# A change to a kernel

A Trainium2 kernel in raw Bass. Each change is traced through the code before it is run; then its result is given, and at the end why.

## The inputs

The reference program's inputs, by name, type and shape:

~~~text
x: float32 [3125, 256]
src: int32 [53125]
dst: int32 [53125]
edge_attr_4: float32 [53125, 4]
edge_attr_8: float32 [53125, 8]
node_vec1: float32 [3125, 1]
L0_gnn_W_sc0: float32 [64, 64]
L0_gnn_W_sc1: float32 [64, 64]
L0_gnn_W_lin1_0: float32 [64, 64]
L0_gnn_W_lin1_1: float32 [64, 64]
L0_gnn_fc_w0: float32 [8, 64]
L0_gnn_fc_w1: float32 [64, 256]
L0_gnn_W_lin2_0: float32 [128, 64]
L0_gnn_W_lin2_1: float32 [128, 64]
L0_ffn_gamma: float32 [256]
L0_ffn_beta: float32 [256]
L0_ffn_Wr: float32 [256, 8]
L0_ffn_br: float32 [8]
L0_ffn_W1: float32 [8, 256, 512]
L0_ffn_b1: float32 [8, 512]
L0_ffn_W2: float32 [8, 512, 256]
L0_ffn_b2: float32 [8, 256]
L1_gnn_W1: float32 [256, 256]
L1_gnn_a_src1: float32 [4, 64]
L1_gnn_a_dst1: float32 [4, 64]
L1_gnn_b1: float32 [256]
L1_gnn_W2: float32 [256, 256]
L1_gnn_a_src2: float32 [4, 64]
L1_gnn_a_dst2: float32 [4, 64]
L1_gnn_b2: float32 [256]
L1_gnn_W3: float32 [256, 256]
L1_gnn_a_src3: float32 [4, 64]
L1_gnn_a_dst3: float32 [4, 64]
L1_gnn_b3: float32 [256]
L1_ffn_W_gat: float32 [256, 16]
L1_ffn_att_src: float32 [4, 4]
L1_ffn_att_dst: float32 [4, 4]
L1_ffn_b_gat: float32 [16]
L1_ffn_ln_gamma: float32 [16]
L1_ffn_ln_beta: float32 [16]
L1_ffn_W1: float32 [4, 256, 512]
L1_ffn_b1: float32 [4, 512]
L1_ffn_W2: float32 [4, 512, 256]
L1_ffn_b2: float32 [4, 256]
L1_ffn_edge_index: int32 [2, 32768]
~~~

## The kernel

This version passes the check below. Parts that the changes do not touch are left out, as marked.

~~~python
import numpy as np
from contextlib import ExitStack
from collections import namedtuple
import concourse.bass as bass
from concourse import mybir
F32 = mybir.dt.float32
BF16 = mybir.dt.bfloat16
I32 = mybir.dt.int32
ALU = mybir.AluOpType
ACT = mybir.ActivationFunctionType
AX = mybir.AxisListType
ds = bass.ds
P = 128
N = 3125
D = 256
NB = -(-N // P)
NPAD = NB * P
SORT_G = 3
G = 4
LAG = 2
RING = 4
# ... lines 22 to 25 left out
def edge_plan(edges, width):
    step = 2 * SORT_G
    tiles = -(-(-(-edges // P)) // step) * step
# ... lines 29 to 32 left out
def serial(eng, sem, base=0):
    n = [0]
    def step(ins):
        ins.then_inc(sem, 1)
        n[0] += 1
        eng.wait_ge(sem, base + n[0])
    return step
def load_blocks(eng, regs, ap):
    eng.load(regs, ap)
    return [eng.snap(r, min_val=0, max_val=NB - 1) for r in regs]
class Scope:
# ... lines 44 to 53 left out
    def sb(self, name, shape, dt=F32):
        return self.ctx.enter_context(self.nc.sbuf_tensor(f"{self.name}_{name}", shape, dt))
    def ps(self, name, shape, dt=F32):
        return self.ctx.enter_context(self.nc.psum_tensor(f"{self.name}_{name}", shape, dt))
    def sem(self, name):
        self.used.append(self.nc.alloc_semaphore(f"{self.name}_{name}"))
        return self.used[-1]
    def sems(self, name, n):
        return [self.sem(f"{name}{i}") for i in range(n)]
def make_constants(nc, S):
    c = Constants(
        ident=S.sb("ident", [P, P]), ident_b=S.sb("ident_b", [P, P], BF16),
# ... lines 66 to 68 left out
    with Scope(nc, "const") as L:
        ramp_i = L.sb("ramp_i", [P, P], I32)
        part_i = L.sb("part_i", [P, 1], I32)
        made = L.sem("made")
# ... lines 73 to 91 left out
def sort_edges(nc, C, plan, tag, src, dst, attr, sorted_dram, block_of):
    T, KT, W, g = plan.tiles, plan.out, plan.width, SORT_G
    H = NB + 1
    with Scope(nc, f"sort{tag}") as L:
# ... lines 96 to 103 left out
        low = L.sb("low", [P, T], BF16)
        rec = L.sb("rec", [P, T * W])
        rec3 = rec[:, :].rearrange("p (t w) -> p t w", w=W)
# ... lines 107 to 177 left out
        with Scope(nc, f"base{tag}") as B:
# ... lines 179 to 189 left out
            bchain, tiles_made, roomy, excl, cmp, summed = (
# ... lines 191 to 233 left out
        oh2, blkT_made, blkT_copied, rows_made, snapped, counted, looked, added, placed, rec_ready, gate = (
# ... lines 235 to 237 left out
        n_it = T // (2 * g)
        with nc.Block() as block:
            @block.vector
            def _(dve):
                dve.sem_inc(placed, 1)
                with dve.Fori(0, n_it) as i:
                    for s in range(2):
# ... lines 245 to 255 left out
                        for q in range(g):
                            dve.wait_ge(looked, u * g + 2 * g)
                            last = nc.vector.scalar_tensor_tensor(
# ... lines 259 to 267 left out
            def _(act):
                with act.Fori(0, n_it) as i:
                    for s in range(2):
# ... lines 271 to 273 left out
                        nc.scalar.activation(rec_out[s][:, :], rec[:, ds(t * W, g * W)], ACT.Copy).then_inc(rec_ready, 1)
                        act.wait_ge(blkT_made, u + 1)
                        act.wait_ge(looked, u * g)
                        nc.scalar.activation(blkT[s][0:H, :], blkT_ps[s][0:H, 0:g * P], ACT.Copy).then_inc(blkT_copied, 1)
                        for q in range(g):
                            act.wait_ge(counted, u * g + q + g)
                            nc.scalar.activation(snap[s][0:H, q * P:(q + 1) * P], hist_ps[0:H, 0:P],
                                                 ACT.Copy).then_inc(snapped, 1)
            @block.tensor
            def _(pe):
                nc.tensor.matmul(hist_ps[0:H, 0:P], C.ident[0:H, 0:H], first[0:H, :],
                                 start=True, stop=False, skip_group_check=True).then_inc(counted, g)
                pe.sem_inc(looked, g)
# ... lines 287 to 315 left out
            def _(pool):
                with pool.Fori(0, n_it) as i:
                    for s in range(2):
                        u = i * 2 + s
                        pool.wait_ge(placed, u + 2)
                        nc.gpsimd.sem_inc(gate, 1)
                        pool.wait_ge(rec_ready, u + 1)
                        nc.gpsimd.sem_inc(gate, 1)
# ... lines 324 to 327 left out
                for s in range(2):
                    pool.wait_ge(sent[s], n_it * 16 * g)
def loads(eng, sem, pairs):
    for dst, src in pairs:
        eng.dma_start(dst, src).then_inc(sem, 16)
    return 16 * len(pairs)
class Edges:
    def __init__(self, S, tag, plan):
        KT, R = plan.out, plan.rows
        self.plan = plan
        self.src = S.sb(f"{tag}src", [P, KT], I32)
        self.low = S.sb(f"{tag}low", [P, KT])
# ... lines 340 to 349 left out
        self.rec3 = None
def prepare_edges(nc, C, E, tag, rec_dram, rec):
    KT, W, R = E.plan.out, E.plan.width, E.plan.rows
    E.rec3 = rec[:, :].rearrange("p (k w) -> p k w", w=W)
    with Scope(nc, f"prep{tag}") as L:
# ... lines 355 to 362 left out
        got, chain, turned, copied, ended = (L.sem(n) for n in ("got", "chain", "turned", "copied", "ended"))
        with nc.Block() as block:
            @block.sync
            def _(sp):
                by_tile = rec_dram.rearrange("(k r) w -> r k w", r=P)
                for k in range(0, KT, 8 * G):
                    n = min(8 * G, KT - k)
                    sp.dma_start(E.rec3[:, k:k + n, :], by_tile[:, k:k + n, :]).then_inc(got, 16)
            @block.tensor
            def _(pe):
                pe.wait_ge(got, 16 * -(-KT // (8 * G)))
                for q in range(G):
                    mm = nc.tensor.transpose(dst_ps[0:R, q * P:(q + 1) * P], E.rec3[:, q::G, 1], C.ident[:, :])
                mm.then_inc(turned, 1)
                pe.wait_ge(copied, 1)
                nc.tensor.transpose(ends_ps[0:4, 0:R], dst_s[0:R, 0:1].to_broadcast([R, 4]), C.ident[0:R, 0:R])
                nc.tensor.transpose(ends_ps[0:4, R:2 * R], dst_s[0:R, 511:512].to_broadcast([R, 4]),
                                    C.ident[0:R, 0:R]).then_inc(ended, 1)
            @block.vector
            def _(dve):
                link = serial(dve, chain)
                dve.wait_ge(got, 16 * -(-KT // (8 * G)))
# ... lines 385 to 392 left out
                link(nc.vector.tensor_copy(E.low[:, :], b_i[:, :]))
                link(nc.vector.tensor_scalar(b_f[:, :], E.rec3[:, :, 1], 0.0, 1024.0, ALU.min, ALU.mult))
                link(nc.vector.tensor_tensor(E.low[:, :], E.low[:, :], b_f[:, :], ALU.add))
                link(nc.vector.tensor_copy(E.low_b[:, :], E.low[:, :]))
                dve.wait_ge(turned, 1)
# ... lines 398 to 421 left out
def layer_norm(nc, tag, src, dst, width=D, eps=1e-5, scale=None, shift=None):
    with Scope(nc, f"ln{tag}") as L:
# ... lines 424 to 427 left out
        counted, var_ready, root, chain, normed = (
            L.sem(n) for n in ("counted", "var_ready", "root", "chain", "normed"))
        s6 = stats[:, :].rearrange("p (b t) -> p b t", t=6)
        with nc.Block() as block:
            @block.vector
            def _(dve):
                link = serial(dve, chain)
                with dve.Fori(0, NB) as b:
                    nc.vector.bn_stats(stats[:, ds(b * 6, 6)], src[:, ds(b * width, width)]).then_inc(counted, 1)
# ... lines 437 to 447 left out
                with dve.Fori(0, NB) as b:
                    nc.vector.tensor_scalar(dst[:, ds(b * width, width)], src[:, ds(b * width, width)],
                                            mean[:, ds(b, 1)], dev[:, ds(b, 1)],
                                            ALU.subtract, ALU.mult).then_inc(normed, 1)
                if scale is not None:
                    dve.wait_ge(normed, NB)
                    d3 = dst[:, :].rearrange("p (b d) -> p b d", d=width)
                    link(nc.vector.tensor_tensor(d3, d3, scale.unsqueeze(1).to_broadcast([P, NB, width]), ALU.mult))
                    link(nc.vector.tensor_tensor(d3, d3, shift.unsqueeze(1).to_broadcast([P, NB, width]), ALU.add))
            @block.scalar
            def _(act):
                act.wait_ge(var_ready, 1)
                nc.scalar.activation(dev[:, :], dev[:, :], ACT.Sqrt).then_inc(root, 1)
MUL = 64
def equivariant_layer(nc, C, S, a, E, block_of, x, table):
    KT = E.plan.out
# ... lines 464 to 470 stand in the diff
            w = M.sb("w", [MUL, 4 * MUL])
            xs = M.sb("xs", [P, D])
            xT = M.sb("xT", [MUL, 4 * P])
            row = [M.sb(f"row{s}", [P, D]) for s in range(2)]
            xT_ps = M.ps("xT_ps", [P, 512])
            o_ps = M.ps("o_ps", [P, 512])
            gate, ld, zed, split, turned, copied, made, owned, rowed, chain = (
                M.sem(n) for n in ("gate", "ld", "zed", "split", "turned", "copied", "made", "owned", "rowed", "chain"))
            stored = M.sems("stored", 2)
            with nc.Block() as block:
                @block.sync
                def _(sp):
                    loads(sp, ld, [(w[:, 0:64], a["L0_gnn_W_sc0"]), (w[:, 64:128], a["L0_gnn_W_lin1_0"]),
                                   (w[:, 128:192], a["L0_gnn_W_sc1"]), (w[:, 192:256], a["L0_gnn_W_lin1_1"]),
                                   (z[:, :], a["node_vec1"])])
                @block.vector
                def _(dve):
                    link = serial(dve, chain)
                    dve.wait_ge(ld, 80)
                    w3 = w[:, :].rearrange("p (g k v) -> p g k v", g=2, k=2)
                    link(nc.vector.tensor_scalar(w3[:, :, 0, :], w3[:, :, 0, :], float(np.float32(np.sin(np.pi / 8))),
                                                 None, ALU.mult))
                    nc.vector.tensor_scalar(z8[:, :], z[:, :], MUL ** -0.5, None, ALU.mult).then_inc(zed, 1)
                    dve.wait_ge(zed, 1)
# ... lines 495 to 502 stand in the diff
                    with dve.Fori(0, NB // 2) as i:
                        node(i * 2, 0, i * 2, i * 16)
                        node(i * 2 + 1, 1, i * 2 + 1, i * 16)
                    node(NB - 1, 0, NB - 1, 16 * (NB // 2))
                @block.scalar
                def _(act):
                    with act.Fori(0, NB) as b:
                        act.wait_ge(turned, b)
                        xb = xn[:, ds(b * D, D)]
                        nc.scalar.activation(xs[:, 0:MUL], xb[:, 0:MUL], ACT.Copy)
                        nc.scalar.activation(xs[:, MUL:D].rearrange("p (c u) -> p u c", c=3),
                                             xb[:, MUL:D].rearrange("p (u c) -> p u c", c=3), ACT.Copy).then_inc(split, 1)
                        act.wait_ge(turned, b + 1)
                        act.wait_ge(made, b)
                        nc.scalar.activation(xT[:, :], xT_ps[0:MUL, :], ACT.Copy).then_inc(copied, 1)
                @block.tensor
                def _(pe):
                    pe.wait_ge(ld, 80)
                    pe.wait_ge(zed, 1)
                    with pe.Fori(0, NB) as b:
                        pe.wait_ge(split, b + 1)
                        pe.wait_ge(copied, b)
                        pe.sem_inc(gate, 1)
                        for j in range(4):
                            mm = nc.tensor.transpose(xT_ps[0:MUL, j * P:(j + 1) * P], xs[:, j * MUL:(j + 1) * MUL],
                                                     C.ident[:, :])
                        mm.then_inc(turned, 1)
                        pe.wait_ge(copied, b + 1)
                        pe.wait_ge(rowed, b)
                        for j in range(4):
                            k = 0 if j == 0 else 2 * MUL
                            mm = nc.tensor.matmul(o_ps[:, j * P:(j + 1) * P], xT[:, j * P:(j + 1) * P],
                                                  w[:, k:k + 2 * MUL], start=True, stop=True)
                        mm.then_inc(made, 1)
                @block.gpsimd
                def _(pool):
                    def store(b, s, n):
                        pool.wait_ge(rowed, n + 1)
                        nc.gpsimd.dma_start(table[ds(b * P, P), 0:D], row[s][:, :]).then_inc(stored[s], 16)
                    with pool.Fori(0, NB // 2) as i:
                        store(i * 2, 0, i * 2)
                        store(i * 2 + 1, 1, i * 2 + 1)
                    store(NB - 1, 0, NB - 1)
                    pool.wait_ge(stored[0], 16 * (NB // 2 + 1))
                    pool.wait_ge(stored[1], 16 * (NB // 2))
# ... lines 548 to 560 stand in the diff
            hid_ps = M.ps("hid_ps", [P, 512])
            w_ps = [M.ps(f"w_ps{s}", [P, 1024]) for s in range(2)]
            sum_ps = [M.ps(f"sum_ps{s}", [P, 512]) for s in range(2)]
            ld, ready, chain, idxed, attred, turned, copied, hidden, silued, weighted = (
                M.sem(n) for n in ("ld", "ready", "chain", "idxed", "attred", "turned", "copied", "hidden", "silued",
# ... lines 566 to 588 stand in the diff
                                    got[s][:, t * D:(t + 1) * D], None, table[:, 0:D],
# ... lines 590 to 688 stand in the diff
                                    nc.tensor.matmul(o[:, (5 + c) * MUL:(6 + c) * MUL], lhs[1 + c], m[:, 4 * MUL:5 * MUL],
                                                     start=False, stop=False)
# ... lines 691 to 705 stand in the diff
                    w0, w1 = a["L0_gnn_W_lin2_0"], a["L0_gnn_W_lin2_1"]
                    loads(sp, ld, [(w2[0:64, 0:64], w0[64:128, :]), (w2[64:128, 0:64], w0[0:64, :]),
                                   (w2[0:64, 64:128], w1[64:128, :]), (w2[64:128, 64:128], w1[0:64, :])])
                @block.vector
                def _(dve):
                    dve.wait_ge(ld, 64)
                    k = float(np.float32(np.cos(np.pi / 8))) / np.sqrt(16.0) / np.sqrt(2.0 * MUL)
# ... lines 713 to 727 stand in the diff
                        act.wait_ge(turned, b)
                        sums = acc[:, ds(b * 512, 512)]
                        nc.scalar.activation(y[:, 0:2 * MUL], sums[:, 0:2 * MUL], ACT.Copy)
                        for g in range(2):
                            last = nc.scalar.activation(
                                y[:, 2 * MUL:].rearrange("p (c g u) -> p c g u", g=2, c=3)[:, :, g, :],
                                sums[:, (2 + 3 * g) * MUL:(5 + 3 * g) * MUL].rearrange("p (c u) -> p c u", c=3), ACT.Copy)
                        last.then_inc(taken, 1)
                        act.wait_ge(turned, b + 1)
                        act.wait_ge(made, b)
                        nc.scalar.activation(yT[:, :], yT_ps[:, :], ACT.Copy).then_inc(copied, 1)
                @block.tensor
                def _(pe):
                    pe.wait_ge(ready, 1)
                    pe.wait_ge(ld, 64)
                    with pe.Fori(0, NB) as b:
                        pe.wait_ge(taken, b + 1)
                        pe.wait_ge(copied, b)
                        for j in range(4):
                            mm = nc.tensor.transpose(yT_ps[:, j * P:(j + 1) * P], y[:, j * P:(j + 1) * P], C.ident[:, :])
                        mm.then_inc(turned, 1)
                        pe.wait_ge(copied, b + 1)
                        pe.wait_ge(mixed_s, b)
                        for j in range(4):
                            mm = nc.tensor.matmul(o_ps[:, j * MUL:(j + 1) * MUL], yT[:, j * P:(j + 1) * P],
                                                  w2[:, 0:MUL] if j == 0 else w2[:, MUL:], start=True, stop=True)
                        mm.then_inc(made, 1)
def broadcast_rows(ap):
    return ap.partition_broadcast(P)
def gating(nc, tag, logits, gates, n):
    with Scope(nc, f"gate{tag}") as L:
# ... lines 759 to 764 left out
        chain, expd, ready, ramped = L.sem("chain"), L.sem("expd"), L.sem("ready"), L.sem("ramped")
# ... lines 766 to 768 left out
        with nc.Block() as block:
# ... lines 770 to 774 left out
            def _(dve):
# ... lines 776 to 778 left out
                link(nc.vector.tensor_tensor(e3, ramp[:, :].unsqueeze(1).to_broadcast([P, n, n]),
                                             ramp[:, :].unsqueeze(2).to_broadcast([P, n, n]), ALU.is_lt))
                link(nc.vector.tensor_reduce(top[:, :], l3, AX.X, ALU.max))
                nc.vector.tensor_tensor(g3, l3, top[:, :].unsqueeze(2).to_broadcast([P, NB, n]),
                                        ALU.subtract).then_inc(ready, 1)
                for e in range(n):
                    for out, op in ((above, ALU.is_gt), (ties, ALU.is_equal)):
                        last = nc.vector.tensor_tensor(
                            out[:, :].rearrange("p (b e f) -> p b e f", e=n, f=n)[:, :, e, :], l3,
                            l3[:, :, e:e + 1].to_broadcast([P, NB, n]), op)
                link(last)
                t3 = ties[:, :].rearrange("p (b k) -> p b k", b=NB)
                link(nc.vector.tensor_tensor(t3, t3, early[:, :].unsqueeze(1).to_broadcast([P, NB, n * n]), ALU.mult))
# ... lines 792 to 799 left out
            def _(act):
                act.wait_ge(ready, 1)
                nc.scalar.activation(gates[:, :], gates[:, :], ACT.Exp).then_inc(expd, 1)
HID = 512
def experts(nc, C, tag, xn, x, n, a, w1, b1, w2, b2, wr=None, br=None, gates=None):
    KD, KH = D // P, HID // P
    with Scope(nc, f"moe{tag}") as L:
# ... lines 807 to 811 left out
        with Scope(nc, f"moet{tag}") as M:
            block_in = M.sb("block_in", [P, D])
            turned = M.sb("turned", [P, D])
# ... lines 815 to 818 left out
            ld, taken, flipped, copied, kept, routed, logged = (
                M.sem(s) for s in ("ld", "taken", "flipped", "copied", "kept", "routed", "logged"))
            with nc.Block() as block:
# ... lines 822 to 827 left out
                def _(act):
                    with act.Fori(0, NB) as b:
                        act.wait_ge(flipped, b)
                        nc.scalar.activation(block_in[:, :], xn[:, ds(b * D, D)], ACT.Copy).then_inc(taken, 1)
# ... lines 832 to 834 left out
                        nc.scalar.activation(turned[:, :], t_ps[:, 0:D], ACT.Copy).then_inc(copied, 1)
                @block.vector
                def _(dve):
                    with dve.Fori(0, NB) as b:
                        dve.wait_ge(copied, b + 1)
                        nc.vector.tensor_copy(xnT3[:, :, ds(b * P, P)],
                                              turned[:, :].rearrange("p (k n) -> p k n", k=KD)).then_inc(kept, 1)
# ... lines 842 to 846 left out
                def _(pe):
                    if wr is not None:
                        pe.wait_ge(ld, 16 * (KD + 1))
                    with pe.Fori(0, NB) as b:
                        pe.wait_ge(taken, b + 1)
# ... lines 852 to 862 left out
                        else:
                            pe.sem_inc(routed, 1)
        if wr is not None:
            gating(nc, tag, logits, gates, n)
        with Scope(nc, f"moeb{tag}") as M:
# ... lines 868 to 871 left out
            o_ps = M.ps("o_ps", [P, 512])
            ld, gate, taken, flipped, copied, made, added = (
                M.sem(s) for s in ("ld", "gate", "taken", "flipped", "copied", "made", "added"))
            with nc.Block() as block:
# ... lines 876 to 879 left out
                def _(act):
                    with act.Fori(0, NB) as b:
                        act.wait_ge(flipped, b)
                        nc.scalar.activation(g_in[:, :], gates[:, ds(b * n, n)], ACT.Copy).then_inc(taken, 1)
                        act.wait_ge(flipped, b + 1)
                        act.wait_ge(made, b)
                        nc.scalar.activation(gT[:, :], t_ps[0:n, 0:P], ACT.Copy).then_inc(copied, 1)
                @block.vector
                def _(dve):
                    with dve.Fori(0, NB) as b:
                        dve.wait_ge(made, b + 1)
                        xb = x[:, ds(b * D, D)]
                        nc.vector.tensor_tensor(xb, xb, o_ps[:, 0:D], ALU.add).then_inc(added, 1)
                @block.tensor
                def _(pe):
                    pe.wait_ge(ld, 16)
                    with pe.Fori(0, NB) as b:
                        pe.wait_ge(taken, b + 1)
                        pe.wait_ge(copied, b)
                        pe.sem_inc(gate, 1)
                        nc.tensor.transpose(t_ps[0:n, 0:P], g_in[:, :], C.ident[:, :]).then_inc(flipped, 1)
                        pe.wait_ge(copied, b + 1)
                        pe.wait_ge(added, b)
                        pe.sem_inc(gate, 1)
                        nc.tensor.matmul(o_ps[:, 0:D], gT[:, :], b2_s[:, :], start=True, stop=True).then_inc(made, 1)
        BG = 5
        NG = BG * P
        groups = NB // BG
        half = NG // 2
        with Scope(nc, f"moee{tag}") as M:
# ... lines 910 to 915 left out
            gelued, up, down, added, done = (
                M.sem(s) for s in ("gelued", "up", "down", "added", "done"))
            ld = M.sems("ld", 2)
            per = groups * KH * 2
            with nc.Block() as block:
# ... lines 921 to 988 left out
                def _(dve):
                    dve.sem_inc(added, 1)
                    with dve.Fori(0, n // 2) as i:
                        for s in range(2):
                            for b in range(NB):
# ... lines 994 to 997 left out
                                xb = x[:, b * D:(b + 1) * D]
# ... lines 999 to 1001 left out
def turned_one_hots(nc, C, tag, E, columns, out_dram):
    KT = E.plan.out
    with Scope(nc, f"oht{tag}") as L:
# ... lines 1005 to 1008 left out
        n_it = KT // (2 * G)
# ... lines 1010 to 1045 left out
def segment_softmax(nc, C, tag, E, scores):
    KT, R = E.plan.out, E.plan.rows
    with Scope(nc, f"seg{tag}") as L:
# ... lines 1049 to 1055 left out
        runs = L.sb("runs", [4, 2 * P])
        carry = L.sb("carry", [P, 8])
        with Scope(nc, f"sega{tag}") as M:
            e_ps = M.ps("e_ps", [P, 2048])
            small = M.ps("small", [P, 512])
            with nc.Block() as block:
                @block.vector
                def _(dve):
# ... lines 1064 to 1083 left out
                    for k, out in ((0, E.out_first), (4, E.out_last)):
                        for h in range(4):
                            part = peak[0:R, h * 512:(h + 1) * 512]
                            last = nc.vector.scalar_tensor_tensor(part, out[0:R, :], carry[0:R, k + h:k + h + 1], part,
# ... lines 1088 to 1122 left out
def gat_layer(nc, C, S, a, n, E, block_of, h_in, acc, table, oht_src, oht_dst):
    KT, DW = E.plan.out, D + 4
    with Scope(nc, f"gat{n}") as L:
# ... lines 1126 to 1128 left out
        with Scope(nc, f"gatn{n}") as M:
# ... lines 1130 to 1138 left out
            o_ps = M.ps("o_ps", [P, 512])
            ld, chain, ready, taken, flipped, copied, made, rowed = (
                M.sem(s) for s in ("ld", "chain", "ready", "taken", "flipped", "copied", "made", "rowed"))
            stored = M.sems("stored", 2)
            with nc.Block() as block:
# ... lines 1144 to 1158 left out
                def _(dve):
# ... lines 1160 to 1162 left out
                    for k in range(2):
                        last = nc.vector.tensor_tensor(p4[:, k, :, :], w3[:, k, 0:D].unsqueeze(1).to_broadcast([P, 2, D]),
                                                       att[:, :].rearrange("p (g f) -> p g f", g=2), ALU.mult)
                    link(last)
                    for k in range(2):
                        last = nc.vector.tensor_reduce(
# ... lines 1169 to 1210 left out
        with Scope(nc, f"gats{n}") as M:
# ... lines 1212 to 1218 left out
            looked, chosen, multed, reduced, summed = (
                M.sem(s) for s in ("looked", "chosen", "multed", "reduced", "summed"))
            came = M.sems("came", 2)
            n_it = KT // (2 * G)
# ... lines 1223 to 1276 left out
        with Scope(nc, f"gata{n}") as M:
            idx = [M.sb(f"idx{s}", [P, G], I32) for s in range(RING)]
            got = [M.sb(f"got{s}", [P, G * D]) for s in range(RING)]
            msg = [M.sb(f"msg{s}", [P, G * DW]) for s in range(RING)]
            pick = [M.sb(f"pick{s}", [P, G * P]) for s in range(RING)]
            sum_ps = [M.ps(f"sum_ps{s}", [P, 512]) for s in range(LAG * G)]
            idxed, gate, weighed, copied, summed, added, cleared = (
                M.sem(s) for s in ("idxed", "gate", "weighed", "copied", "summed", "added", "cleared"))
            arrived = M.sems("arrived", RING)
            n_it = KT // (RING * G)
            with nc.Block() as block:
# ... lines 1288 to 1310 left out
                def _(dve):
                    blk_regs = [dve.alloc_register(f"gata{n}_blk{t}") for t in range(G)]
# ... lines 1313 to 1327 left out
                    def step(u, s, arrivals, more=True):
                        blks = load_blocks(dve, blk_regs, block_of[0:1, ds(u * G, G)])
                        f = (s + LAG) % RING
                        if more:
                            choose(u + LAG, f)
                            dve.wait_ge(arrived[f], arrivals)
                        for t in range(G):
                            if more:
                                last = weigh(u + LAG, f, t)
                            if t == 0:
                                dve.wait_ge(summed, u + RING + 1)
                            take(u, s, t, blks[t])
                        if more:
                            last.then_inc(weighed, 1)
# ... lines 1342 to 1345 left out
                    for u in range(LAG):
                        choose(u, u)
                        dve.wait_ge(arrived[u], 16 * G)
                        for t in range(G):
                            last = weigh(u, u, t)
# ... lines 1351 to 1369 left out
def gat_output(nc, a, n, acc, h, x):
    DW = D + 4
    with Scope(nc, f"gato{n}") as L:
# ... lines 1373 to 1375 left out
        ld, chain, squares, root = L.sem("ld"), L.sem("chain"), L.sem("squares"), L.sem("root")
# ... lines 1377 to 1379 left out
        with nc.Block() as block:
# ... lines 1381 to 1384 left out
            def _(dve):
# ... lines 1386 to 1388 left out
                for hd in range(4):
                    c = slice(hd * 64, (hd + 1) * 64)
                    last = nc.vector.tensor_tensor(h3[:, :, c], a3[:, :, c], i3[:, :, hd:hd + 1].to_broadcast([P, NB, 64]),
# ... lines 1392 to 1412 left out
def router(nc, C, S, a, E, block_of, xn, table, oht_dst, gates):
    KT, F = E.plan.out, 20
# ... lines 1415 to 1425 left out
            o_ps = M.ps("o_ps", [P, 512])
            ld, chain, taken, flipped, copied, made, kept, ready, stored = (
                M.sem(s) for s in ("ld", "chain", "taken", "flipped", "copied", "made", "kept", "ready", "stored"))
# ... lines 1429 to 1478 left out
        msg = L.sb("msg", [P, KT * F])
# ... lines 1480 to 1485 left out
            idxed, gate, looked, taken = (M.sem(s) for s in ("idxed", "gate", "looked", "taken"))
            arrived, came = M.sems("arrived", 2), M.sems("came", 2)
# ... lines 1488 to 1594 left out
            ld, chain = M.sem("ld"), M.sem("chain")
# ... lines 1596 to 1629 left out
        zeroed, got = L.sem("zeroed"), L.sem("got")
# ... lines 1631 to 1652 left out
GNN = edge_plan(53125 + 625, 16)
# ... lines 1654 to 1656 left out
        C = make_constants(nc, S)
# ... lines 1658 to 1665 left out
        block_of = S.sb("block_of", [1, GNN.out], I32)
# ... lines 1667 to 1709 left out
        ld = L.sem("ld")
# ... lines 1711 to 1722 left out
    src, dst = a.pop("src"), a.pop("dst")
# ... lines 1724 to 1727 left out
    attr = np.zeros((GNN.tiles * P, GNN.width), np.float32)
# ... lines 1729 to 1748 left out
~~~

## The check

Each version is built for the chip and then run in the instruction-level simulator with its race detector on. The run must end, and the outputs must be finite and agree with the reference within bounds. A version can fail by a data race, a semaphore race, a deadlock, NaN or inf, wrong values, a read of memory that it has not written, or a refusal by the build. The simulator fills memory that was never written with NaN and refuses most reads of bytes that still belong to an earlier tile.

## Change 1, to the kernel above

~~~diff
--- before.py
+++ after.py
@@ -464,7 +464,6 @@
     with Scope(nc, "eq") as L:
         z = L.sb("z", [P, NB])
         z8 = L.sb("z8", [P, NB])
-        own = L.sb("own", [P, NB * D])
         with Scope(nc, "eqn") as M:
             xn = M.sb("xn", [P, NB * D])
             layer_norm(nc, "eq", x, xn)
@@ -495,8 +494,12 @@
                     def node(b, s, n, before):
                         dve.wait_ge(made, n + 1)
                         o3 = o_ps[:, :].rearrange("p (j k v) -> p j k v", j=4, k=2)
-                        nc.vector.tensor_scalar(own[:, ds(b * D, D)].rearrange("p (j v) -> p j v", j=4),
-                                                o3[:, :, 0, :], z8[:, ds(b, 1)], None, ALU.mult).then_inc(owned, 1)
+                        xb = x[:, ds(b * D, D)]
+                        nc.vector.scalar_tensor_tensor(xb[:, 0:MUL], o3[:, 0, 0, :], z8[:, ds(b, 1)], xb[:, 0:MUL],
+                                                       ALU.mult, ALU.add)
+                        x3 = xb[:, MUL:].rearrange("p (u c) -> p c u", c=3)
+                        nc.vector.scalar_tensor_tensor(x3, o3[:, 1:4, 0, :], z8[:, ds(b, 1)], x3, ALU.mult,
+                                                       ALU.add).then_inc(owned, 1)
                         dve.wait_ge(stored[s], before)
                         nc.vector.tensor_scalar(row[s][:, :].rearrange("p (j v) -> p j v", j=4),
                                                 o3[:, :, 1, :], z8[:, ds(b, 1)], None, ALU.mult).then_inc(rowed, 1)
@@ -548,13 +551,13 @@
         acc = L.sb("acc", [P, NB * 512])
         with Scope(nc, "eqe") as M:
             fc0 = M.sb("fc0", [G * 8, G * MUL])
-            fc1 = M.sb("fc1", [MUL, 4 * MUL])
-            idx = [M.sb(f"idx{s}", [P, G], I32) for s in range(2)]
-            got = [M.sb(f"got{s}", [P, G * D]) for s in range(2)]
+            fc1 = M.sb("fc1", [2 * MUL, 4 * MUL])
+            idx = [M.sb(f"idx{s}", [P, G], I32) for s in range(RING)]
+            got = [M.sb(f"got{s}", [P, G * D]) for s in range(RING)]
             attr = [M.sb(f"attr{s}", [P, G * 8]) for s in range(2)]
             attrT = M.sb("attrT", [G * 8, P])
-            hid = M.sb("hid", [MUL, G * P])
-            pick = M.sb("pick", [P, G * P])
+            hid = [M.sb(f"hid{s}", [2 * MUL, G * MUL]) for s in range(2)]
+            pick = [M.sb(f"pick{s}", [P, G * P]) for s in range(2)]
             picks = [M.sb(f"picks{s}", [P, G * 4 * P]) for s in range(2)]
             msg = [M.sb(f"msg{s}", [P, G * 512]) for s in range(2)]
             small_ps = M.ps("small_ps", [P, 512])
@@ -566,23 +569,36 @@
                                    "weighted"))
             picked, scaled, messaged, summed, added, gate, cleared = (
                 M.sem(n) for n in ("picked", "scaled", "messaged", "summed", "added", "gate", "cleared"))
-            arrived = M.sems("arrived", 2)
-            n_it = KT // (2 * G)
+            arrived = M.sems("arrived", RING)
+            V = KT // G
+            n_it = V // RING
+            AHEAD = 4
+            def steps(eng, step):
+                for u in range(-AHEAD, 0):
+                    step(u, u % RING, u // RING)
+                with eng.Fori(0, n_it - 1) as i:
+                    for s in range(RING):
+                        step(i * RING + s, s, i)
+                for s in range(RING):
+                    step(V - RING + s, s, n_it - 1)
+            def there(v):
+                return not isinstance(v, int) or 0 <= v < V
+            def after(eng, sem, count):
+                if not isinstance(count, int) or count > 0:
+                    eng.wait_ge(sem, count)
             with nc.Block() as block:
                 @block.sync
                 def _(sp):
                     sp.wait_ge(cleared, 2)
-                    loads(sp, ld, [(fc0[8 * t:8 * t + 8, MUL * t:MUL * t + MUL], a["L0_gnn_fc_w0"]) for t in range(G)]
-                          + [(fc1[:, :], a["L0_gnn_fc_w1"])])
+                    loads(sp, ld, [(fc0[8 * t:8 * t + 8, MUL * k:MUL * k + MUL], a["L0_gnn_fc_w0"])
+                                   for t, k in enumerate((0, 2, 1, 3))]
+                          + [(fc1[k * MUL:(k + 1) * MUL, :], a["L0_gnn_fc_w1"]) for k in range(2)])
                 @block.gpsimd
                 def _(pool):
                     nc.gpsimd.memset(fc0[:, :], 0.0).then_inc(cleared, 1)
                     with pool.Fori(0, n_it) as i:
-                        for s in range(2):
-                            u = i * 2 + s
-                            pool.wait_ge(messaged, u * G)
-                            nc.gpsimd.tensor_copy(idx[s][:, :], E.src[:, ds(u * G, G)]).then_inc(idxed, 1)
-                            pool.wait_ge(idxed, u + 1)
+                        for s in range(RING):
+                            pool.wait_ge(idxed, i * RING + s + 1)
                             nc.gpsimd.sem_inc(gate, 1)
                             for t in range(G):
                                 nc.gpsimd.indirect_dma_start(
@@ -590,99 +606,96 @@
                                     bass.IndirectOffsetOnAxis(ap=idx[s][:, t:t + 1], axis=0)).then_inc(arrived[s], 16)
                 @block.vector
                 def _(dve):
+                    blk_regs = [dve.alloc_register(f"eqe_blk{t}") for t in range(G)]
                     link = serial(dve, chain)
                     nc.vector.memset(acc[:, :], 0.0).then_inc(cleared, 1)
-                    dve.sem_inc(messaged, G)
                     dve.wait_ge(cleared, 2)
-                    dve.wait_ge(ld, 16 * (G + 1))
+                    dve.wait_ge(ld, 16 * (G + 2))
                     link(nc.vector.tensor_scalar(fc1[:, :], fc1[:, :], MUL ** -0.5, None, ALU.mult))
                     nc.vector.tensor_scalar(fc1[:, 3 * MUL:], fc1[:, 3 * MUL:], 3 ** -0.5, None,
                                             ALU.mult).then_inc(ready, 1)
                     dve.wait_ge(ready, 1)
-                    with dve.Fori(0, n_it) as i:
-                        for s in range(2):
-                            u = i * 2 + s
-                            blks = [dve.value_load(block_of[0:1, ds(u * G + t, 1)], min_val=0, max_val=NB - 1)
-                                    for t in range(G)]
-                            dve.wait_ge(scaled, u)
+                    def message(v, s, t):
+                        src = got[s][:, t * D:(t + 1) * D]
+                        w = w_ps[s % 2][:, t * D:(t + 1) * D]
+                        out = msg[s % 2][:, t * 512:(t + 1) * 512].rearrange("p (g f) -> p g f", g=2)
+                        nc.vector.tensor_tensor(out[:, :, 0:MUL], w[:, 0:2 * MUL].rearrange("p (g u) -> p g u", g=2),
+                                                src[:, 0:MUL].unsqueeze(1).to_broadcast([P, 2, MUL]), ALU.mult)
+                        nc.vector.tensor_tensor(
+                            out[:, :, MUL:].rearrange("p g (c u) -> p g c u", c=3),
+                            w[:, 2 * MUL:].rearrange("p (g u) -> p g u", g=2).unsqueeze(2).to_broadcast([P, 2, 3, MUL]),
+                            src[:, MUL:].rearrange("p (c u) -> p c u", c=3).unsqueeze(1).to_broadcast([P, 2, 3, MUL]),
+                            ALU.mult).then_inc(messaged, 1)
+                    def step(u, s, i):
+                        if there(u):
+                            blks = load_blocks(dve, blk_regs, block_of[0:1, ds(u * G, G)])
+                        if there(u + 2):
+                            after(dve, scaled, u + 1)
                             nc.vector.tensor_tensor(
-                                pick[:, :].rearrange("p (t d) -> p t d", t=G),
+                                pick[s % 2][:, :].rearrange("p (t d) -> p t d", t=G),
                                 C.ramp[:, :].unsqueeze(1).to_broadcast([P, G, P]),
-                                E.low[:, ds(u * G, G)].unsqueeze(2).to_broadcast([P, G, P]),
+                                E.low[:, ds((u + 2) * G, G)].unsqueeze(2).to_broadcast([P, G, P]),
                                 ALU.is_equal).then_inc(picked, 1)
-                            dve.wait_ge(arrived[s], (i + 1) * (16 * G))
-                            dve.wait_ge(weighted, u + 1)
-                            for t in range(G):
-                                src = got[s][:, t * D:(t + 1) * D]
-                                w = w_ps[s][:, t * D:(t + 1) * D]
-                                out = msg[s][:, t * 512:(t + 1) * 512].rearrange("p (g f) -> p g f", g=2)
-                                dve.wait_ge(summed, u * G)
-                                nc.vector.tensor_tensor(out[:, :, 0:MUL], w[:, 0:2 * MUL].rearrange("p (g u) -> p g u", g=2),
-                                                        src[:, 0:MUL].unsqueeze(1).to_broadcast([P, 2, MUL]), ALU.mult)
-                                nc.vector.tensor_tensor(
-                                    out[:, :, MUL:].rearrange("p g (c u) -> p g c u", c=3),
-                                    w[:, 2 * MUL:].rearrange("p (g u) -> p g u", g=2).unsqueeze(2).to_broadcast([P, 2, 3, MUL]),
-                                    src[:, MUL:].rearrange("p (c u) -> p c u", c=3).unsqueeze(1).to_broadcast([P, 2, 3, MUL]),
-                                    ALU.mult).then_inc(messaged, 1)
-                            for t in range(G):
-                                dve.wait_ge(summed, u * G + t + 1 + G)
-                                dve.wait_ge(added, u * G + t)
+                        if there(u + 1):
+                            s1 = (s + 1) % RING
+                            dve.wait_ge(arrived[s1], (i + (1 + (s + 1) // RING)) * (16 * G))
+                            dve.wait_ge(weighted, u + 2)
+                            after(dve, summed, (u + 1) * G)
+                        for t in range(G):
+                            if there(u + 1):
+                                message(u + 1, s1, t)
+                            if there(u):
+                                dve.wait_ge(summed, u * G + (t + 1 + G))
+                                dve.wait_ge(added, u * G + (t + 2))
                                 dst = acc[:, ds(blks[t] * 512, 512)]
                                 nc.vector.tensor_tensor(dst, dst, sum_ps[t % 2][:, :], ALU.add).then_inc(added, 1)
+                    dve.sem_inc(added, 2)
+                    steps(dve, step)
                 @block.scalar
                 def _(act):
-                    with act.Fori(0, n_it) as i:
-                        for s in range(2):
-                            u = i * 2 + s
-                            act.wait_ge(turned, u)
-                            nc.scalar.activation(attr[s][:, :].rearrange("p (t f) -> p t f", t=G),
-                                                 E.rec3[:, ds(u * G, G), 6:14], ACT.Copy).then_inc(attred, 1)
-                            act.wait_ge(turned, u + 1)
-                            act.wait_ge(hidden, u)
+                    def step(u, s, i):
+                        if there(u + 2):
+                            act.wait_ge(hidden, u + 3)
+                            after(act, weighted, u + 1)
+                            nc.scalar.activation(hid[s % 2][:, :], hid_ps[:, 0:G * MUL], ACT.Silu,
+                                                 scale=8 ** -0.5).then_inc(silued, 1)
+                        if there(u + 3):
+                            act.wait_ge(turned, u + 4)
+                            after(act, hidden, u + 3)
                             nc.scalar.activation(attrT[:, :], small_ps[0:G * 8, 0:P], ACT.Copy).then_inc(copied, 1)
-                            act.wait_ge(hidden, u + 1)
-                            act.wait_ge(weighted, u)
-                            nc.scalar.activation(hid[:, :], hid_ps[0:MUL, :], ACT.Silu, scale=8 ** -0.5).then_inc(silued, 1)
-                            act.wait_ge(picked, u + 1)
-                            act.wait_ge(summed, u * G)
+                        if there(u + 1):
+                            act.wait_ge(picked, u + 2)
+                            after(act, summed, (u + 1) * G)
                             for t in range(G):
                                 for c in range(4):
                                     k = (t * 4 + c) * P
-                                    last = nc.scalar.activation(picks[s][:, k:k + P], pick[:, t * P:(t + 1) * P], ACT.Copy,
-                                                                scale=E.rec3[:, ds(u * G + t, 1), 2 + c])
+                                    last = nc.scalar.activation(
+                                        picks[(s + 1) % 2][:, k:k + P], pick[(s + 1) % 2][:, t * P:(t + 1) * P], ACT.Copy,
+                                        scale=E.rec3[:, ds((u + 1) * G + t, 1), 2 + c])
                             last.then_inc(scaled, 1)
+                        if there(u + 4):
+                            after(act, turned, u + 3)
+                            nc.scalar.activation(attr[s % 2][:, :].rearrange("p (t f) -> p t f", t=G),
+                                                 E.rec3[:, ds((u + 4) * G, G), 6:14], ACT.Copy).then_inc(attred, 1)
+                            after(act, messaged, (u + 1) * G)
+                            nc.scalar.activation(idx[s][:, :], E.src[:, ds((u + 4) * G, G)], ACT.Copy).then_inc(idxed, 1)
+                    steps(act, step)
                 @block.tensor
                 def _(pe):
-                    pe.sem_inc(summed, G)
-                    pe.wait_ge(ready, 1)
-                    pe.wait_ge(ld, 16 * (G + 1))
-                    with pe.Fori(0, n_it) as i:
-                        for s in range(2):
-                            u = i * 2 + s
-                            pe.wait_ge(attred, u + 1)
-                            pe.wait_ge(copied, u)
-                            nc.tensor.transpose(small_ps[0:G * 8, 0:P], attr[s][:, :], C.ident[:, :]).then_inc(turned, 1)
-                            pe.wait_ge(copied, u + 1)
-                            pe.wait_ge(silued, u)
-                            for t in range(G):
-                                mm = nc.tensor.matmul(hid_ps[0:MUL, t * P:(t + 1) * P], fc0[:, t * MUL:(t + 1) * MUL],
-                                                      attrT[:, :], start=True, stop=True)
-                            mm.then_inc(hidden, 1)
-                            pe.wait_ge(silued, u + 1)
-                            pe.wait_ge(messaged, u * G)
-                            for t in range(G):
-                                mm = nc.tensor.matmul(w_ps[s][:, t * D:(t + 1) * D], hid[:, t * P:(t + 1) * P], fc1[:, :],
-                                                      start=True, stop=True)
-                            mm.then_inc(weighted, 1)
+                    def step(u, s, i):
+                        if there(u + 3):
+                            pe.wait_ge(attred, u + 4)
+                            after(pe, copied, u + 3)
+                            nc.tensor.transpose(small_ps[0:G * 8, 0:P], attr[(s + 3) % 2][:, :],
+                                                C.ident[:, :]).then_inc(turned, 1)
+                        if there(u):
                             pe.wait_ge(scaled, u + 1)
-                            for t in range(G):
-                                pe.wait_ge(messaged, u * G + t + 1 + G)
-                                if s == 0 and t < 2:
-                                    pe.wait_ge(added, i * (2 * G) + max(t - 1, 0))
-                                else:
-                                    pe.wait_ge(added, u * G + t - 1)
-                                lhs = [picks[s][:, (t * 4 + c) * P:(t * 4 + c + 1) * P] for c in range(4)]
-                                m = msg[s][:, t * 512:(t + 1) * 512]
+                        for t in range(G):
+                            if there(u):
+                                pe.wait_ge(messaged, u * G + (t + 1))
+                                pe.wait_ge(added, u * G + (t + 1))
+                                lhs = [picks[s % 2][:, (t * 4 + c) * P:(t * 4 + c + 1) * P] for c in range(4)]
+                                m = msg[s % 2][:, t * 512:(t + 1) * 512]
                                 o = sum_ps[t % 2]
                                 nc.tensor.matmul(o[:, MUL:5 * MUL], lhs[0], m[:, 0:4 * MUL], start=True, stop=False)
                                 for c in range(3):
@@ -691,15 +704,36 @@
                                     mm = nc.tensor.matmul(o[:, 0:MUL], lhs[1 + c], m[:, (5 + c) * MUL:(6 + c) * MUL],
                                                           start=False, stop=c == 2)
                                 mm.then_inc(summed, 1)
+                            if there(u + 2):
+                                if t == 0:
+                                    pe.wait_ge(silued, u + 3)
+                                if t % 2 == 0:
+                                    after(pe, messaged, u * G + (t + 2))
+                                half = slice(t // 2 * MUL, (t // 2 + 1) * MUL)
+                                mm = nc.tensor.matmul(w_ps[s % 2][:, t * D:(t + 1) * D],
+                                                      hid[s % 2][half, t % 2 * P:(t % 2 + 1) * P], fc1[half, :],
+                                                      start=True, stop=True)
+                        if there(u + 2):
+                            mm.then_inc(weighted, 1)
+                        if there(u + 3):
+                            pe.wait_ge(copied, u + 4)
+                            after(pe, silued, u + 3)
+                            for k in range(2):
+                                mm = nc.tensor.matmul(hid_ps[:, k * P:(k + 1) * P], fc0[:, k * P:(k + 1) * P],
+                                                      attrT[:, :], start=True, stop=True)
+                            mm.then_inc(hidden, 1)
+                    pe.sem_inc(summed, G)
+                    pe.wait_ge(ready, 1)
+                    pe.wait_ge(ld, 16 * (G + 2))
+                    steps(pe, step)
         with Scope(nc, "eqo") as M:
             w2 = M.sb("w2", [P, 2 * MUL])
             y = M.sb("y", [P, 512])
             yT = M.sb("yT", [P, 512])
-            mixed = M.sb("mixed", [P, D])
             yT_ps = M.ps("yT_ps", [P, 512])
             o_ps = M.ps("o_ps", [P, 512])
-            ld, ready, taken, turned, copied, made, mixed_s, outed = (
-                M.sem(n) for n in ("ld", "ready", "taken", "turned", "copied", "made", "mixed_s", "outed"))
+            ld, ready, taken, turned, copied, made, mixed_s = (
+                M.sem(n) for n in ("ld", "ready", "taken", "turned", "copied", "made", "mixed_s"))
             with nc.Block() as block:
                 @block.sync
                 def _(sp):
@@ -713,15 +747,12 @@
                     nc.vector.tensor_scalar(w2[:, :], w2[:, :], float(k), None, ALU.mult).then_inc(ready, 1)
                     with dve.Fori(0, NB) as b:
                         dve.wait_ge(made, b + 1)
-                        nc.vector.scalar_tensor_tensor(mixed[:, :], o_ps[:, 0:D], z[:, ds(b, 1)], own[:, ds(b * D, D)],
-                                                       ALU.mult, ALU.add).then_inc(mixed_s, 1)
-                        dve.wait_ge(mixed_s, b + 1)
                         xb = x[:, ds(b * D, D)]
-                        nc.vector.tensor_tensor(xb[:, 0:MUL], xb[:, 0:MUL], mixed[:, 0:MUL], ALU.add)
-                        x3 = xb[:, MUL:].rearrange("p (u c) -> p u c", c=3)
-                        nc.vector.tensor_tensor(x3, x3, mixed[:, MUL:].rearrange("p (c u) -> p u c", c=3),
-                                                ALU.add).then_inc(outed, 1)
-                        dve.wait_ge(outed, b + 1)
+                        nc.vector.scalar_tensor_tensor(xb[:, 0:MUL], o_ps[:, 0:MUL], z[:, ds(b, 1)], xb[:, 0:MUL],
+                                                       ALU.mult, ALU.add)
+                        x3 = xb[:, MUL:].rearrange("p (u c) -> p c u", c=3)
+                        nc.vector.scalar_tensor_tensor(x3, o_ps[:, MUL:D].rearrange("p (c u) -> p c u", c=3),
+                                                       z[:, ds(b, 1)], x3, ALU.mult, ALU.add).then_inc(mixed_s, 1)
                 @block.scalar
                 def _(act):
                     with act.Fori(0, NB) as b:
~~~

### Trace

1. Hunks in order.
- 464: `own` is removed.
- 495: `node` adds the o_ps half k=0 into `x` with two scalar_tensor_tensor instructions; `owned` is still incremented.
- 548: `fc1` has 128 partitions, `idx`/`got` get RING=4 slots, `hid` and `pick` get two.
- 566: four `arrived` semaphores, helpers `steps`/`there`/`after`, new fc0 column order, two fc1 loads; the index copy leaves Pool.
- 590: DVE, ACT and PE bodies become skewed steps; the base on `messaged` goes, `added` gains a base of 2.
- 691: PE weight and hidden matmuls are placed among the sums.
- 713: `mixed` and `outed` are removed; `x` is updated straight from o_ps.

2. `node`. Is `x` in the right layout? o_ps is (j k v). j=0 goes to `xb[:, 0:MUL]`. j=1..3 is [P,3,64], and `"p (u c) -> p c u"` gives [P,3,64]. The old chain used the same (c u) to (u c) mapping, and `own` was not multiplied by z later, so the sum is unchanged. Each instruction has one PSUM tensor, one SBUF tensor and a pointer scalar. Input and output of `x` are identical patterns. PE reuses o_ps after `rowed`, incremented by the last DVE reader. `layer_norm` has consumed `x` into `xn` in an earlier block. Closed.

3. Weight layout. `enumerate((0, 2, 1, 3))` puts t=0 at columns 0:64, t=1 at 128:192, t=2 at 64:128, t=3 at 192:256. Hidden matmul k=0 takes columns 0:128, so partitions 0:64 hold t=0 and 64:128 hold t=2; k=1 gives t=1 and t=3. The reader uses half `t // 2` and column block `t % 2`: t=0 (low, 0), t=1 (low, 1), t=2 (high, 0), t=3 (high, 1). All match. `fc1` is loaded in both halves, so both operands start on the same partition, 0 or 64. Loads are 4+2=6, and the waits are 16*(G+2)=96. fc0 is cleared before loading through `cleared` 2.

4. PSUM. small 1, hid 1, w 4, sum 2: eight banks. Do two row tiles write one bank? For w, t=0,1 use rows 0:64 and bank 0; t=2,3 use rows 64:128 and bank 1. The Trainium skill's PSUM page warns of different row tiles in one bank × quadrant; here the banks differ. Hidden matmuls both use rows 0:32. The w groups are single matmuls, so a start in a bank disturbs no open partial sum; the open sums lie in sum_ps.

5. First trips, ACT and PE.
- u=-4: ACT makes attr 0 and idx 0.
- u=-3: PE transposes tile 0 (attred 1); ACT copies it (turned 1, copied 1); PE makes hidden 1; ACT makes attr 1 and idx 1.
- u=-2: PE transposes tile 1 with attred 2 and copied 1. ACT does silu 0 on hidden 1, copies attrT 1 on turned 2 and hidden 1. PE writes w tile 0 (silued 1, weighted 1), then hidden 2 after copied 2. DVE makes pick 0.
- u=-1: PE transposes tile 2; ACT silu 1, copied 3, picks 0 on picked 1 giving scaled 1. PE gives weighted 2 and hidden 3. DVE makes pick 1, waits arrived[0] >= (-1+2)*64=64 and weighted 1, and sends messages 0.
No wait points forward to its own engine.

6. u=0. DVE pick 2 waits scaled 1; message tile 1 needs weighted 2 and summed 4, the base. PE t=0 needs scaled 1, messaged 1, added 1; base is 2. Its w tile 2 needs silued 3, from ACT's first action, which needs hidden 3 and weighted 1, both already made. DVE writes message (1,0), then waits summed 5, which PE has made. PE at t=2 needs added 3, one add completed. ACT picks 1 needs summed 4, and idx 4 needs messaged 4, all present. Is there a cycle? None appears.

7. u=1. DVE message 2 waits arrived[2] 64, weighted 3, summed 8; tile 0's four sums plus base 4 give 8. At u=3, s1=0 and the wait is (0+2)*64=128, tile 4 in slot 0. PE transposes tile 4 on attred 5 from ACT's step 0.

8. Reuse in a middle trip u.
- pick[s%2] for u+2: last reader is tile u, scaled u+1.
- picks and msg for u+1: last reader is tile u-1, summed G+u*G=(u+1)*G.
- hid for u+2: tile u, weighted u+1. hid_ps for u+3: silued u+3.
- attrT for u+3: hidden u+3. small_ps: copied u+3. attr for u+4: tile u+2, turned u+3.
- w_ps tile u+2, bank 0: messages 0 and 1 of tile u, messaged u*4+2; bank 1: u*4+4. The t=1 and t=3 writes follow behind those waits.
- sum_ps for index n=4u+t: add n-2 leaves `added` at 2+n-1=n+1, exactly the wait. DVE waits n+2 before an add, so all earlier adds to `acc` are complete, even on a repeated block.

9. Gather ring. Could Pool overwrite got[s] early? Pool waits `idxed` i*4+s+1. ACT fills idx for u+4 after messaged (u+1)*4, so tile u has been read. Those messages followed arrived[s], so the old indirect DMAs have finished with idx[s] too. The DMA page of the Trainium skill warns that overlapping DMAs on one semaphore can satisfy a wait early; here four DMAs share a slot semaphore, but the wait is for all 64 and the next four start only after it. The ACT int32 copy runs in fp32 internally; node indices near 3125 are exact.

10. Last trips. Loop u ends at V-5; u=V-4..V-1 are Python integers. V-4 handles attr V which `there` excludes, transpose V-1, w V-2, message V-3. V-3 makes w V-1; V-2 messages V-1, with s=2, s1=3, arrived (n_it)*64. V-1 only sums and adds. KT divisibility by 16 matches the attention loop's `KT // (RING * G)`. The plan's computation is left out.

11. Registers. `load_blocks` reuses four registers and snaps them before use, as the attention step does. The unroll gives 16 values in the loop and 16 in the tail, short lived; the builder's limit is not printed. Space: `own` frees 25,600 bytes; two more `got` and one `pick` add 10,240; `hid` stays 2,048 in all. Growth is negative.

12. eqo. `mixed_s` now rides on the second `x` update, the last o_ps reader, and PE waits `mixed_s` b. Its two `x` ranges are disjoint, each b touches its own columns, and `outed` guarded only the reuse of `mixed`, which is removed.

13. Weighing: no certain or possible fault was found. The riskiest new access is the PE write of w tile u+2 into banks DVE reads for tile u, closed by `after(pe, messaged, u * G + (t + 2))`; next is the four-slot gather, closed by `after(act, messaged, (u + 1) * G)`. The remaining doubt is builder limits on registers. The forecast is a pass.

Verdict before the run: it passes the check (chance of passing: 87 in 100).

### Result

The version passed the check.

## Why change 1 passed

A near version failed with a data race:

~~~text
PsumBankConflict: PSUM bank conflict (core 0): PE WRITE(eqe_w_ps0) and the earlier PE WRITE(eqe_w_ps0) both use PSUM bank 2, partitions 0-31, and nothing orders them: the earlier instruction is PE instruction #2737 and engine PE is only synchronized with PE instructions through #2735. PSUM collision: two Tensor Engine matmuls from different row tiles (stationary operands at SBUF partitions 0 and 64, tiling mode 64x128) write the same PSUM bank quadrant (partitions 0-127 and 0-127) without ordering. The PE array runs different row tiles of one tiling mode concurrently; on trn2 this is NRT error 1004 (PSUM_COLLISION) at 4 or more fp32 columns per matmul and silently wrong sums at 1-2 columns.
[cut]
~~~

From that version to this one:

~~~diff
--- before.py
+++ after.py
@@ -591,5 +591,6 @@
                 def _(sp):
                     sp.wait_ge(cleared, 2)
-                    loads(sp, ld, [(fc0[8 * t:8 * t + 8, MUL * t:MUL * t + MUL], a["L0_gnn_fc_w0"]) for t in range(G)]
+                    loads(sp, ld, [(fc0[8 * t:8 * t + 8, MUL * k:MUL * k + MUL], a["L0_gnn_fc_w0"])
+                                   for t, k in enumerate((0, 2, 1, 3))]
                           + [(fc1[k * MUL:(k + 1) * MUL, :], a["L0_gnn_fc_w1"]) for k in range(2)])
                 @block.gpsimd
@@ -709,7 +710,7 @@
                                 if t % 2 == 0:
                                     after(pe, messaged, u * G + (t + 2))
-                                half = slice(t % 2 * MUL, (t % 2 + 1) * MUL)
+                                half = slice(t // 2 * MUL, (t // 2 + 1) * MUL)
                                 mm = nc.tensor.matmul(w_ps[s % 2][:, t * D:(t + 1) * D],
-                                                      hid[s % 2][half, t // 2 * P:(t // 2 + 1) * P], fc1[half, :],
+                                                      hid[s % 2][half, t % 2 * P:(t % 2 + 1) * P], fc1[half, :],
                                                       start=True, stop=True)
                         if there(u + 2):
~~~

The easiest place to break was the new 64-row packing of `hid` and `fc1`. Each `w_ps` slot is two banks of 512 fp32, so t=0,1 write the first bank and t=2,3 the second. `half = slice(t // 2 * MUL, (t // 2 + 1) * MUL)` gives t=0,1 stationary rows 0 to 63 and t=2,3 rows 64 to 127, so each bank is written from one row tile only. The fc0 order `enumerate((0, 2, 1, 3))` puts the hidden units of t=2,3 in the upper half, and `t % 2 * P` picks the matching columns.

The near version had `t % 2` in `half` and loaded fc0 in plain order. Its t=0 and t=1 matmuls then wrote one bank from partitions 0 and 64, and the second did not wait for the first to complete. The message names that: both writes are to `eqe_w_ps0`, bank 2, with stationary operands at partitions 0 and 64, and PE synchronized only through #2735 while the earlier write is #2737. With `small_ps` and `hid_ps` allocated first, one bank each, bank 2 is the first bank of `w_ps0`, so the pair is t=0 and t=1; t=2 and t=3 had the same fault in the second bank.

The rule comes from the message and from the PSUM page: PE queue order does not keep different row tiles of one tiling mode apart in one bank and quadrant. The skewed waits also hold, notably `after(pe, messaged, u * G + (t + 2))` before a bank of `w_ps` is rewritten.

On a chip. No chip run of this version is shown, and a pass in the simulator leaves that open.

The trace in hindsight. The forecast was right. Step 4 decided it: it asked whether two row tiles write one bank and found t=0,1 on rows 0:64 in bank 0 and t=2,3 on rows 64:128 in bank 1. Step 3 showed that the fc0 order matches this split. The recounts agree: `sum_ps` waits of n+1 and n+2, `arrived` 64 and 128, the last looped u of V-5, and 25,600 bytes freed against 10,240 added by `got` and `pick`. Step 10 rested on the left-out plan for KT, and step 11 on an unprinted register limit; the pass settles both for this build. Step 13 ranked the `messaged` wait first, while the near run shows the row-tile split was the closer risk.

To carry over. When matmuls with a short contraction are packed into different row halves of the PE array, list the stationary start partition and PSUM bank of each one, and check that no bank and quadrant gets writes from two row tiles of one tiling mode without a wait or an explicit drain between them.
